# A change to a kernel

A Trainium2 kernel in raw Bass. Each change is traced through the code before it is run; then its result is given, and at the end why.

## The inputs

The reference program's inputs, by name, type and shape:

~~~text
x: float32 [4, 512, 128]
ctx_768: float32 [4, 154, 96]
mask_BxS_bf1: bool [4, 512]
mask_BxS2_bf1: bool [4, 154]
mask_BxS2_bk0: bool [4, 154]
g_xattn: float32 [4]
g_ffn: float32 [4]
L0_xattn_Wq: float32 [128, 128]
L0_xattn_Wk: float32 [96, 128]
L0_xattn_Wv: float32 [96, 128]
L0_xattn_W_film_in: float32 [128, 256]
L0_xattn_b_film_in: float32 [256]
L0_xattn_W_film_out: float32 [128, 256]
L0_xattn_b_film_out: float32 [256]
L0_xattn_g_norm_in: float32 [128]
L0_xattn_b_norm_in: float32 [128]
L0_xattn_g_norm_out: float32 [128]
L0_xattn_b_norm_out: float32 [128]
L0_xattn_g_ffn: float32 [128]
L0_xattn_b_ffn: float32 [128]
L0_xattn_W1: float32 [128, 512]
L0_xattn_b1: float32 [512]
L0_xattn_W2: float32 [512, 128]
L0_xattn_b2: float32 [128]
L0_xattn_log_dt: float32 [128]
L0_xattn_A_re: float32 [128, 64]
L0_xattn_A_im: float32 [128, 64]
L0_xattn_C_re: float32 [128, 64]
L0_xattn_C_im: float32 [128, 64]
L0_xattn_D_skip: float32 [128]
L0_xattn_mod_gate: float32 []
L0_ffn_weight: float32 [128, 128]
L0_ffn_ln_gamma: float32 [128]
L0_ffn_ln_beta: float32 [128]
L1_xattn_ln_x_g: float32 [96]
L1_xattn_ln_x_b: float32 [96]
L1_xattn_ln_l_g: float32 [128]
L1_xattn_ln_l_b: float32 [128]
L1_xattn_qn_g: float32 [64]
L1_xattn_kn_g: float32 [64]
L1_xattn_Wq: float32 [128, 128]
L1_xattn_Wkv: float32 [256, 96]
L1_xattn_Wlkv: float32 [256, 128]
L1_xattn_Wo: float32 [128, 128]
L1_xattn_bo: float32 [128]
L1_ffn_router_w: float32 [64, 128]
L1_ffn_correction_bias: float32 [64]
L1_ffn_up_w: float32 [64, 128, 64]
L1_ffn_down_w: float32 [64, 64, 128]
L1_ffn_shared_up_w: float32 [128, 256]
L1_ffn_shared_down_w: float32 [256, 128]
L2_xattn_Wq: float32 [128, 1024]
L2_xattn_Wk: float32 [96, 1024]
L2_xattn_Wv: float32 [96, 1024]
L2_xattn_Wo: float32 [1024, 128]
L2_xattn_bo: float32 [128]
L2_ffn_router_w: float32 [128, 64]
L2_ffn_shared_gate_w: float32 [128, 64]
L2_ffn_shared_up_w: float32 [128, 64]
L2_ffn_shared_down_w: float32 [64, 128]
L2_ffn_expert_gate_k: float32 [64, 128, 64]
L2_ffn_expert_up_k: float32 [64, 128, 64]
L2_ffn_expert_down_k: float32 [64, 64, 128]
L3_xattn_Wq: float32 [128, 1024]
L3_xattn_Wk: float32 [96, 1024]
L3_xattn_Wv: float32 [96, 1024]
L3_xattn_Wout: float32 [1024, 128]
L3_xattn_bout: float32 [128]
L3_ffn_Wg: float32 [128, 8]
L3_ffn_bg: float32 [8]
L3_ffn_W1: float32 [8, 128, 512]
L3_ffn_b1: float32 [8, 512]
L3_ffn_W2: float32 [8, 512, 128]
L3_ffn_b2: float32 [8, 128]
~~~

## The kernel

This version passes the check below. Parts that the changes do not touch are left out, as marked.

~~~python
import concourse.bass as bass
from concourse import mybir
from contextlib import ExitStack
FP32 = mybir.dt.float32
BF16 = mybir.dt.bfloat16
U8 = mybir.dt.uint8
ALU = mybir.AluOpType
ACT = mybir.ActivationFunctionType
AX = mybir.AxisListType
BATCH, SEQ, DIM = 4, 512, 128
KEYS, CDIM = 154, 96
PART = 128
TOKENS = BATCH * SEQ
TILES = TOKENS // PART
BLOCKS = TOKENS // 512
# ... lines 16 to 25 left out
class Chain:
    def __init__(self, eng, sem):
        self.eng, self.sem, self.n = eng, sem, 0
# ... lines 29 to 31 left out
    def wait(self):
        if self.n:
            self.eng.wait_ge(self.sem, self.n)
    def clear(self):
# ... lines 36 to 41 stand in the diff
            return ctx.enter_context(nc.sbuf_tensor(name, shape, dt))
        self.x = sb("x_tokens", [PART, TILES, DIM])
        self.xn = sb("x_norm", [PART, TILES, DIM])
# ... lines 45 to 50 left out
        self.semaphores = []
    def semaphore(self, nc, name):
        self.semaphores.append(nc.alloc_semaphore(name=name))
        return self.semaphores[-1]
    def clear_semaphores(self, nc):
        share = lambda n: self.semaphores[n::4]
# ... lines 57 to 73 left out
        for s in self.semaphores:
            nc.release_semaphore(s)
        self.semaphores = []
# ... lines 77 to 88 left out
def setup(nc, m, a):
    with ExitStack() as ctx:
        sem = lambda n: m.semaphore(nc, n)
# ... lines 92 to 136 left out
def norm(nc, m, name, src, eps, dst, turned_to=None, T_scale=None, T_bias=None):
    with ExitStack() as ctx:
        sb = lambda n, s: ctx.enter_context(nc.sbuf_tensor(f"{name}_{n}", s, FP32))
        sem = lambda n: m.semaphore(nc, f"{name}_{n}")
# ... lines 141 to 180 left out
    half = rest["half"]
# ... lines 182 to 193 left out
    def __init__(self, kind, layer, prefix, experts, norm_eps=1e-5):
        self.kind, self.layer, self.prefix, self.experts = kind, layer, prefix, experts
        self.hidden = 4096 // experts
        self.rows = PART
def moe(nc, m, a, mix):
    E, kind, p = mix.experts, mix.kind, mix.prefix
    CHUNKS, SLOTS = 32, 4
    TURNS = CHUNKS // SLOTS
    with ExitStack() as ctx:
        sb = lambda n, s, dt=FP32: ctx.enter_context(nc.sbuf_tensor(f"{p}_{n}", s, dt))
        sem = lambda n: m.semaphore(nc, f"{p}_{n}")
# ... lines 205 to 209 left out
        up = sb("up", [DIM, SLOTS, PART])
        up2 = sb("up2", [DIM, SLOTS, PART]) if kind == "swiglu" else None
        down = sb("down", [PART, SLOTS, DIM])
        bias = sb("hidden_bias", [PART, CHUNKS + SLOTS]) if kind == "gelu" else None
        bias_now = sb("hidden_bias_now", [PART, SLOTS]) if kind == "gelu" else None
# ... lines 215 to 221 left out
        w_in, w_used = [sem(f"w_in{j}") for j in range(SLOTS)], sem("w_used")
        h_ready, share_ready = sem("h_ready"), sem("share_ready")
        act_ready, act2_ready, hid_ready, hid_used = sem("act_ready"), sem("act2_ready"), sem("hid_ready"), sem("hid_used")
        first_h, first_act, first_used = sem("first_h"), sem("first_act"), sem("first_used")
        acc_kept, y_turned, x_added = sem("acc_kept"), sem("y_turned"), sem("x_added")
        first_in = sem("first_in")
        bias_set = sem("bias_set")
        LOADS = 3 if kind == "swiglu" else 2
        FIRST_LOADS = {"relu2": 2, "swiglu": 3, "gelu": 2}[kind]
        first_relu = sem("first_relu")
        def up_rows(c, turn, j):
            if kind == "relu2":
                return [a[p + "_up_w"][bass.ds(c * 2, 2)].rearrange("e h i -> h e i")]
            if kind == "swiglu":
# ... lines 236 to 238 left out
        if kind == "relu2":
            down_all = a[p + "_down_w"].rearrange("e i h -> (e i) h")
        elif kind == "swiglu":
# ... lines 242 to 244 left out
        SHARED = {"relu2": [PART, PART], "swiglu": [64], "gelu": []}[kind]
        if SHARED:
            s_up = sb("shared_up", [DIM, len(SHARED), SHARED[0]])
            s_up2 = sb("shared_up2", [DIM, 1, 64]) if kind == "swiglu" else None
            s_down = sb("shared_down", [SHARED[0], len(SHARED), DIM])
        else:
            s_down = sb("bias_down", [8, DIM])
# ... lines 252 to 257 stand in the diff
                elif kind == "swiglu":
                    sp.dma_start(s_up[:, 0, :], a[p + "_shared_gate_w"]).then_inc(first_in, 16)
                    sp.dma_start(s_up2[:, 0, :], a[p + "_shared_up_w"]).then_inc(first_in, 16)
                    sp.dma_start(s_down[:, 0, :], a[p + "_shared_down_w"]).then_inc(first_in, 16)
                else:
                    sp.dma_start(s_down[:], a[p + "_b2"]).then_inc(first_in, 16)
                    sp.dma_start(bias[:, 0:CHUNKS], a[p + "_b1"]).then_inc(first_in, 16)
                def load(j, turn):
                    c = turn * SLOTS + j
                    for w, rows in zip((up, up2), up_rows(c, turn, j)):
                        sp.dma_start(w[:, j, :].rearrange("p (e i) -> p e i", e=rows.shape[1]), rows).then_inc(w_in[j], 16)
                    sp.dma_start(down[:, j, :], down_all[bass.ds(c * PART, PART), :]).then_inc(w_in[j], 16)
                for j in range(SLOTS):
# ... lines 271 to 279 stand in the diff
            @block.tensor
            def _(pe):
                pe.wait_ge(first_in, 16 * FIRST_LOADS)
                if kind == "gelu":
                    for t in range(BLOCKS):
                        pe.matmul(ps_acc[:, t, :], s_down[:], share32[0:8, t * BLOCK:(t + 1) * BLOCK], start=True, stop=False,
                                  skip_group_check=True)
                else:
                    n = 0
                    for s, width in enumerate(SHARED):
                        for t in range(BLOCKS):
                            if n >= 2 or (kind == "swiglu" and n):
                                pe.wait_ge(first_act, n - 1 if kind == "relu2" else n)
                            rhs = m.xt[:, t * BLOCK:(t + 1) * BLOCK]
                            if kind == "relu2":
# ... lines 295 to 302 left out
                def products(it, k, ahead):
                    j, t = divmod(k, BLOCKS)
                    n = it * UNITS + k
                    rhs = m.xt[:, t * BLOCK:(t + 1) * BLOCK]
                    if t == 0:
# ... lines 308 to 324 stand in the diff
                                   start=True, stop=only)
                    if not only:
                        mm = pe.matmul(ps_m[:, k % 2, :], spread[0:64, at], share_low[:, t * BLOCK:(t + 1) * BLOCK],
                                       start=False, stop=True)
                    mm.then_inc(share_ready, 1)
                products(0, 0, 0)
                with pe.Fori(0, TURNS) as it:
                    for k in range(UNITS):
                        j, t = divmod(k, BLOCKS)
                        if k + 1 < UNITS:
# ... lines 335 to 341 stand in the diff
                for t in range(BLOCKS):
                    pe.wait_ge(acc_kept, t + 1)
                    if t >= 2:
                        pe.wait_ge(x_added, t - 1)
                    for at in range(PER_BLOCK):
                        i = t * PER_BLOCK + at
                        mm = pe.transpose(ps_h[:, t % 2, at * PART:(at + 1) * PART], y[:, i * PART:(i + 1) * PART], m.ident[:])
                    mm.then_inc(y_turned, 1)
            @block.scalar
            def _(act):
                n = 0
                for s, width in enumerate(SHARED):
                    for t in range(BLOCKS):
                        act.wait_ge(first_h, n + 1)
                        if kind == "relu2":
                            nc.scalar.activation(act_a[:, n % 2, :], ps_h[:, n % 2, :], ACT.Relu).then_inc(first_relu, 1)
# ... lines 358 to 366 left out
                if kind == "relu2":
                    act.wait_ge(first_act, n)
                with act.Fori(0, TURNS) as it:
                    for k in range(UNITS):
# ... lines 371 to 387 stand in the diff
                                act.wait_ge(bias_set, it * SLOTS + j + 2)
# ... lines 389 to 395 stand in the diff
                if kind == "swiglu":
                    for n in range(BLOCKS):
                        dve.wait_ge(first_relu, n + 1)
                        if n >= 2:
                            dve.wait_ge(first_used, n - 1)
# ... lines 401 to 403 left out
                elif kind == "relu2":
                    dve.wait_ge(first_used, 2 * BLOCKS)
                if kind == "gelu":
                    dve.memset(bias[:, CHUNKS:], 0.0).then_inc(bias_set, 1)
                    dve.wait_ge(first_in, 16 * FIRST_LOADS)
                    dve.wait_ge(bias_set, 1)
                    for j in range(SLOTS - 1):
                        dve.tensor_copy(bias_now[:, j:j + 1], bias[:, j:j + 1]).then_inc(bias_set, 1)
                    dve.tensor_copy(bias_now[:, SLOTS - 1:], bias[:, SLOTS - 1:SLOTS]).then_inc(bias_set, 1)
                with dve.Fori(0, TURNS) as it:
# ... lines 414 to 441 stand in the diff
                            j = k // BLOCKS
                            dve.tensor_scalar(bias_now[:, j:j + 1], bias[:, bass.ds(it * SLOTS + (SLOTS + j), 1)], 1.0, None,
                                              ALU.mult).then_inc(bias_set, 1)
                for t in range(BLOCKS):
                    dve.wait_ge(y_turned, t + 1)
                    rows = m.x[:, t * PER_BLOCK:(t + 1) * PER_BLOCK, :].rearrange("p t d -> p (t d)")
                    dve.scalar_tensor_tensor(rows, ps_h[:, t % 2, :], m.gate[:, LAYERS + mix.layer:LAYERS + mix.layer + 1],
                                             rows, ALU.mult, ALU.add).then_inc(x_added, 1)
def route(nc, m, a, mix, share, share_low, share32, spread):
    E, kind, p = mix.experts, mix.kind, mix.prefix
    ROWS = mix.rows
    with ExitStack() as ctx:
        sb = lambda n, s, dt=FP32: ctx.enter_context(nc.sbuf_tensor(f"{p}_r_{n}", s, dt))
        sem = lambda n: m.semaphore(nc, f"{p}_r_{n}")
# ... lines 456 to 464 left out
        half = sb("half", [PART, TILES, E], BF16)
# ... lines 466 to 472 left out
        rowsT = sb("router_rows", [64, DIM]) if kind == "relu2" else None
        with nc.Block() as block:
            @block.sync
            def _(sp):
                if kind == "relu2":
                    sp.dma_start(rowsT[:], a[p + "_router_w"]).then_inc(router_in, 16)
                    sp.dma_start(offset[:], a[p + "_correction_bias"].rearrange("(o e) -> o e", o=1).to_broadcast([PART, E])).then_inc(offset_in, 16)
                elif kind == "swiglu":
# ... lines 481 to 512 left out
            def _(pe):
                pe.wait_ge(router_in, 16)
                if kind == "relu2":
# ... lines 516 to 543 left out
            def _(dve):
# ... lines 545 to 566 left out
                if kind == "relu2":
# ... lines 568 to 593 left out
                elif kind == "swiglu":
# ... lines 595 to 643 left out
def attention_tables(nc, m, a, at, keysT, values):
    p, H, DH, G = at.prefix, at.heads, at.head_dim, at.G
    GROUPS = H // 4
    with ExitStack() as ctx:
        sb = lambda n, s: ctx.enter_context(nc.sbuf_tensor(f"{p}_pre_{n}", s, FP32))
        sem = lambda n: m.semaphore(nc, f"{p}_pre_{n}")
# ... lines 650 to 761 left out
def attention_tokens(nc, m, at, keysT, values):
    p, G, U = at.prefix, at.G, at.units
    TURNS, UNITS = TILES // 2, 2 * U
    WIDTH = UNIT // G
    with ExitStack() as ctx:
        sb = lambda n, s: ctx.enter_context(nc.sbuf_tensor(f"{p}_{n}", s, FP32))
        sem = lambda n: m.semaphore(nc, f"{p}_{n}")
# ... lines 769 to 779 left out
        tile_ready, s_ready, less_ready, prob_ready = sem("tile_ready"), sem("s_ready"), sem("less_ready"), sem("prob_ready")
        share_ready, scaled_ready, t_ready, t_kept = sem("share_ready"), sem("scaled_ready"), sem("t_ready"), sem("t_kept")
        pv_done, x_added = sem("pv_done"), sem("x_added")
        grouped = lambda v: v.rearrange("p (g k) -> p g k", g=G)
        with nc.Block() as block:
            @block.tensor
            def _(pe):
                def scores(turn, k):
                    if k >= UNITS:
                        turn, k = turn + 1, k - UNITS
                    half, u = divmod(k, U)
                    base = u * UNIT if G == 1 else (u * BATCH + turn // 2) * UNIT
                    if u == 0:
# ... lines 793 to 796 left out
                scores(0, 0)
                scores(0, 1)
                with pe.Fori(0, TURNS) as it:
# ... lines 800 to 806 stand in the diff
                            rows = PART if c < 4 else ULAST
                            out = ps_a[:, k % 2, c * PART:(c + 1) * PART] if c < 4 else ps_b[0:ULAST, 0:PART]
                            if G == 1:
# ... lines 810 to 812 left out
                        mm.then_inc(t_ready, 1)
                        pe.wait_ge(prob_ready, n + 1)
# ... lines 815 to 821 stand in the diff
                            v = values[0:rows, bass.ds(base + c, 1), :].rearrange("k o d -> k (o d)")
                            mm = pe.matmul(ps_o[:, 0:DIM], probT[0:rows, k % 2, c, :], v,
# ... lines 824 to 826 left out
            def _(act):
                with act.Fori(0, TURNS) as it:
                    for k in range(UNITS):
# ... lines 830 to 837 stand in the diff
                                                       bias=less[:, k % 2, g:g + 1], accum_out=total[:, k % 2, g:g + 1])
                        ins.then_inc(prob_ready, 1)
            @block.vector
            def _(dve):
                def fetch(tile, half):
                    dve.tensor_scalar(tile_x[:, half, :], m.xt[:, bass.ds(tile * PART, PART)], 1.0, None,
                                      ALU.mult).then_inc(tile_ready, 1)
                def maxima(n, k):
                    dve.wait_ge(s_ready, n + 1)
# ... lines 847 to 851 left out
                with dve.Fori(0, TURNS) as it:
                    for k in range(UNITS):
# ... lines 854 to 865 stand in the diff
                        if u == U - 1:
                            dve.wait_ge(pv_done, n + 1)
                            rows = m.x[:, bass.ds(it * 2 + half, 1), :].rearrange("p o d -> p (o d)")
                            dve.scalar_tensor_tensor(rows, ps_o[:, 0:DIM], m.gate[:, at.layer:at.layer + 1], rows,
# ... lines 870 to 879 stand in the diff
                                               ALU.mult).then_inc(scaled_ready, 1)
                        else:
                            pool.tensor_tensor(grouped(scaled[:, k % 2, :]), grouped(prob[:, k % 2, :]),
                                               share[:, k % 2, :].unsqueeze(2).to_broadcast([PART, G, WIDTH]),
                                               ALU.mult).then_inc(scaled_ready, 1)
# ... lines 885 to 901 left out
def latent_context(nc, m, a, kT, v, masked):
    R, N = CTX_CHUNK, 2 * BATCH
    with ExitStack() as ctx:
        sb = lambda n, s, dt=FP32: ctx.enter_context(nc.sbuf_tensor(f"latc_{n}", s, dt))
        sem = lambda n: m.semaphore(nc, f"latc_{n}")
# ... lines 907 to 993 left out
def latent_projections(nc, m, a, kT, v, qT, masked):
    with ExitStack() as ctx:
        sb = lambda n, s, dt=FP32: ctx.enter_context(nc.sbuf_tensor(f"latq_{n}", s, dt))
        sem = lambda n: m.semaphore(nc, f"latq_{n}")
# ... lines 998 to 1076 left out
def latent_tokens(nc, m, kT, v, qT, masked):
    U, TURNS, UNITS = 2, TILES // 2, 4
    keys = kT[:].rearrange("p b k -> p (b k)")
    with ExitStack() as ctx:
        sb = lambda n, s: ctx.enter_context(nc.sbuf_tensor(f"lata_{n}", s, FP32))
        sem = lambda n: m.semaphore(nc, f"lata_{n}")
# ... lines 1083 to 1090 left out
        names = ("tile_ready", "s_ready", "mask_added", "less_ready", "prob_ready", "share_ready", "t_ready", "t_kept", "pv_done", "o_kept")
        tile_ready, s_ready, mask_added, less_ready, prob_ready, share_ready, t_ready, t_kept, pv_done, o_kept = (sem(n) for n in names)
        CUT = [(c * PART, PART) for c in range(LAT_CHUNKS)] + [(SEQ, CTX_CHUNK), (SEQ + CTX_CHUNK, CTX_CHUNK)]
        with nc.Block() as block:
            @block.tensor
            def _(pe):
                def scores(turn, k):
                    if k >= UNITS:
                        turn, k = turn + 1, k - UNITS
                    half, u = divmod(k, U)
                    if u == 0:
                        pe.wait_ge(tile_ready, turn * 2 + half + 1)
# ... lines 1103 to 1108 left out
                with pe.Fori(0, TURNS) as it:
                    for k in range(UNITS):
                        n = it * UNITS + k
                        half, u = divmod(k, U)
                        pe.wait_ge(prob_ready, n + 1)
                        for c, (at, rows) in enumerate(CUT):
                            out = ps_a[:, k % 2, c * PART:(c + 1) * PART] if c < 4 else ps_b[0:rows, (c - 4) * PART:(c - 3) * PART]
                            mm = pe.transpose(out, prob[:, k % 2, at:at + rows], m.ident[:])
                        mm.then_inc(t_ready, 1)
# ... lines 1118 to 1136 stand in the diff
            def _(dve):
                def fetch(tile, half):
                    dve.tensor_scalar(tile_q[:, half, :, :].rearrange("p h t -> p (h t)"), qT[:, bass.ds(tile * (2 * PART), 2 * PART)],
                                      1.0, None, ALU.mult).then_inc(tile_ready, 1)
                def maxima(n, k, turn):
                    dve.wait_ge(s_ready, n + 1)
                    part = ps_s[:, k % 2, SEQ:L1_KEYS]
# ... lines 1144 to 1150 left out
                with dve.Fori(0, TURNS) as it:
                    for k in range(UNITS):
                        n = it * UNITS + k
# ... lines 1154 to 1171 stand in the diff
def latent_output(nc, m, a):
    with ExitStack() as ctx:
        sb = lambda n, s: ctx.enter_context(nc.sbuf_tensor(f"lato_{n}", s, FP32))
        sem = lambda n: m.semaphore(nc, f"lato_{n}")
        w, bias = sb("w", [DIM, DIM]), sb("bias", [PART, DIM])
        w_in, steps, turned, kept, y_ready, x_added = (sem(n) for n in ("w_in", "steps", "turned", "kept", "y_ready", "x_added"))
# ... lines 1178 to 1180 left out
        with nc.Block() as block:
# ... lines 1182 to 1204 left out
            def _(dve):
# ... lines 1206 to 1212 left out
                for t in range(BLOCKS):
                    rows = m.x[:, 4 * t:4 * t + 4, :].rearrange("p t d -> p (t d)")
                    dve.wait_ge(y_ready, t + 1)
                    dve.scalar_tensor_tensor(rows, ps_y[:, t, :], gate, rows, ALU.mult, ALU.add).then_inc(x_added, 1)
def ternary(nc, m, a):
    QB, EPS, ROUND = 128.0, 1e-5, 1.5 * 2.0 ** 23
    with ExitStack() as ctx:
        sb = lambda n, s: ctx.enter_context(nc.sbuf_tensor(f"tern_{n}", s, FP32))
        sem = lambda n: m.semaphore(nc, f"tern_{n}")
# ... lines 1222 to 1224 left out
        w_in, steps, rows_done, all_done, w_ready, x_ready, y_ready, x_added = (sem(n) for n in ("w_in", "steps", "rows_done", "all_done", "w_ready", "x_ready", "y_ready", "x_added"))
        ps_y = ctx.enter_context(nc.psum_tensor("tern_ps_y", [PART, 4, BLOCK], FP32))
        with nc.Block() as block:
# ... lines 1228 to 1238 left out
            def _(dve):
# ... lines 1240 to 1259 left out
                for t in range(BLOCKS):
                    rows = m.x[:, 4 * t:4 * t + 4, :].rearrange("p t d -> p (t d)")
                    dve.wait_ge(y_ready, t + 1)
                    dve.scalar_tensor_tensor(rows, ps_y[:, t, :], factor[:], rows, ALU.mult, ALU.add).then_inc(x_added, 1)
# ... lines 1264 to 1292 left out
def film_tables(nc, m, a, keysT, values, masked, weight):
    H = L0_HEADS
    with ExitStack() as ctx:
        sb = lambda n, s, dt=FP32: ctx.enter_context(nc.sbuf_tensor(f"filmt_{n}", s, dt))
        sem = lambda n: m.semaphore(nc, f"filmt_{n}")
# ... lines 1298 to 1374 left out
def film_tokens(nc, m, keysT, values, masked, weight, mod):
    H, W = L0_HEADS, L0_HEADS * KEYS
    keys = keysT[:].rearrange("p b k -> p (b k)")
    with ExitStack() as ctx:
        sb = lambda n, s: ctx.enter_context(nc.sbuf_tensor(f"filma_{n}", s, FP32))
        sem = lambda n: m.semaphore(nc, f"filma_{n}")
# ... lines 1381 to 1389 left out
        ps_f = ctx.enter_context(nc.psum_tensor("filma_ps_f", [PART, BLOCK], FP32))
        names = ("tile_ready", "s_ready", "s_kept", "steps", "top_ready", "e_ready", "share_ready", "left_ready", "prob_ready", "t_ready", "t_kept", "f_ready", "f_kept", "zeroed")
        tile_ready, s_ready, s_kept, steps, top_ready, e_ready, share_ready, left_ready, prob_ready, t_ready, t_kept, f_ready, f_kept, zeroed = (sem(n) for n in names)
        with nc.Block() as block:
            @block.tensor
            def _(pe):
                def scores(turn, h):
                    if h >= 2:
                        turn, h = turn + 1, h - 2
                    n = turn * 2 + h
                    pe.wait_ge(tile_ready, n + 1)
                    base = (turn // 2) * W
                    pe.matmul(ps_s[:, h, 0:BLOCK], tile_x[:, h, :], keys[:, bass.ds(base, BLOCK)], start=True, stop=True)
                    pe.matmul(ps_s[:, h, BLOCK:W], tile_x[:, h, :], keys[:, bass.ds(base + BLOCK, W - BLOCK)], start=True, stop=True).then_inc(s_ready, 1)
                scores(0, 0)
# ... lines 1405 to 1422 stand in the diff
                            mm = pe.matmul(ps_f[:], probT[0:rows, c, :], v[0:rows], start=(c == 0), stop=(c == 1))
                        mm.then_inc(f_ready, 1)
            @block.scalar
            def _(act):
                act.wait_ge(zeroed, 2)
                nc.scalar.activation(e_top[:, 0, 0:1], total[:, 0, 0:1], ACT.Exp).then_inc(e_ready, 1)
                with act.Fori(0, TILES // 2) as it:
# ... lines 1430 to 1438 stand in the diff
                            nc.scalar.activation(e_all[:, h, cols], score[:, h, cols], ACT.Exp, scale=L0_SCALE, bias=bias)
                            nc.scalar.activation(e_rest[:, h, cols], rest[:, h, cols], ACT.Exp, scale=L0_SCALE, bias=bias)
# ... lines 1441 to 1461 stand in the diff
            def _(dve):
# ... lines 1463 to 1476 stand in the diff
                dve.memset(ps_f[:], 0.0).then_inc(zeroed, 1)
                dve.wait_ge(zeroed, 2)
                c = Chain(dve, steps)
                fetch(0, 0)
                fetch(1, 1)
                with dve.Fori(0, TILES // 2) as it:
# ... lines 1483 to 1493 stand in the diff
                                cols = slice(g * KEYS, (g + 1) * KEYS)
                                src = (score if r == 0 else rest)[:, h, cols]
                                c.did(dve.max(top[:, h, g, 8 * r:8 * r + 8], src))
# ... lines 1497 to 1509 left out
def state_kernel(nc, m, a, kernel_dram):
    S = STATES
    with ExitStack() as ctx:
        sb = lambda n, s, dt=FP32: ctx.enter_context(nc.sbuf_tensor(f"ssmk_{n}", s, dt))
        sem = lambda n: m.semaphore(nc, f"ssmk_{n}")
# ... lines 1515 to 1520 left out
        cosy, siny, half, th = sb("cosy", [PART, DIM]), sb("siny", [PART, DIM]), sb("half", [PART, DIM]), sb("th", [PART, DIM])
# ... lines 1522 to 1534 left out
        with nc.Block() as block:
# ... lines 1536 to 1570 left out
            def _(dve):
                c = Chain(dve, steps)
                step = lambda ins: (c.did(ins), c.wait())
                tt = lambda out, a0, a1, op: step(dve.tensor_tensor(out, a0, a1, op))
# ... lines 1575 to 1589 left out
                tt(dt_row[:], dt_row[:], two_n[:].bitcast(FP32), ALU.mult)
                dve.wait_ge(params_in, 32)
                step(dve.tensor_scalar(turns[:], ai, 1.0 / (2 * 3.141592653589793), None, ALU.mult))
                tt(turns[:], turns[:], dt_row[:], ALU.mult)
# ... lines 1594 to 1597 left out
                tt(cang[:], across(turns[:], COARSE), along(coarse_l, COARSE), ALU.mult)
                step(reduced(csin[:], coarse[:], cang[:], 0.0))
                reduced(ccos[:], coarse[:], cang[:], 0.25).then_inc(dve_ready, 1)
                tt(angle[:], across(turns[:], FINE), along(fine_l, FINE), ALU.mult)
# ... lines 1602 to 1606 left out
                tt(th[:], th[:], tmp[:], ALU.mult)
                step(dve.tensor_scalar(th[:], th[:], 2.0, None, ALU.mult))
                tt(wr[:], th[:], cosy[:], ALU.mult)
                tt(half[:], half[:], half[:], ALU.mult)
                step(dve.scalar_tensor_tensor(wr[:], half[:], -2.0, wr[:], ALU.mult, ALU.add))
                step(dve.scalar_tensor_tensor(wi[:], th[:], 1.0, siny[:], ALU.add, ALU.mult))
                tt(den[:], ar, ar, ALU.mult)
                tt(tmp[:], ai, ai, ALU.mult)
                tt(den[:], den[:], tmp[:], ALU.add)
                step(dve.reciprocal(den[:], den[:]))
                tt(qr[:], wr[:], ar, ALU.mult)
                tt(tmp[:], wi[:], ai, ALU.mult)
                tt(qr[:], qr[:], tmp[:], ALU.add)
                tt(qr[:], qr[:], den[:], ALU.mult)
                tt(qi[:], wi[:], ar, ALU.mult)
                tt(tmp[:], wr[:], ai, ALU.mult)
                tt(qi[:], qi[:], tmp[:], ALU.subtract)
                tt(qi[:], qi[:], den[:], ALU.mult)
                tt(wr[:], cr, qr[:], ALU.mult)
                tt(tmp[:], ci, qi[:], ALU.mult)
                tt(wr[:], wr[:], tmp[:], ALU.subtract)
                tt(wi[:], cr, qi[:], ALU.mult)
                tt(tmp[:], ci, qr[:], ALU.mult)
                tt(wi[:], wi[:], tmp[:], ALU.add)
# ... lines 1631 to 1636 left out
                tt(ccos[:], ccos[:], across(c1[:], COARSE), ALU.mult)
                tt(csin[:], csin[:], across(c2[:], COARSE), ALU.mult)
                tt(ccos[:], ccos[:], csin[:], ALU.add)
                tt(coarse[:], ccos[:], cmag[:], ALU.mult)
# ... lines 1641 to 1650 left out
def state_space(nc, m, a, kernel_dram, u, mod, z):
    with ExitStack() as ctx:
        sb = lambda n, s, dt=FP32: ctx.enter_context(nc.sbuf_tensor(f"conv_{n}", s, dt))
        sem = lambda n: m.semaphore(nc, f"conv_{n}")
# ... lines 1655 to 1766 left out
def feed_forward(nc, m, a, z):
    CH = 4
    with ExitStack() as ctx:
        sb = lambda n, s, dt=FP32: ctx.enter_context(nc.sbuf_tensor(f"ff_{n}", s, dt))
        sem = lambda n: m.semaphore(nc, f"ff_{n}")
# ... lines 1772 to 1777 left out
        UNITS = BLOCKS * CH
# ... lines 1779 to 1827 left out
def add_out(nc, m, z):
    with ExitStack() as ctx:
        steps = m.semaphore(nc, "addout_steps")
# ... lines 1831 to 1867 left out
L1_FFN = Mixture("relu2", 1, "L1_ffn", 64)
L2_FFN = Mixture("swiglu", 2, "L2_ffn", 64)
# ... lines 1870 to 1935 left out
    half = np.arange(SEQ) + 0.5
# ... lines 1937 to 1952 left out
~~~

## The check

Each version is built for the chip and then run in the instruction-level simulator with its race detector on. The run must end, and the outputs must be finite and agree with the reference within bounds. A version can fail by a data race, a semaphore race, a deadlock, NaN or inf, wrong values, a read of memory that it has not written, or a refusal by the build. The simulator fills memory that was never written with NaN and refuses most reads of bytes that still belong to an earlier tile.

## Change 1, to the kernel above

~~~diff
--- before.py
+++ after.py
@@ -36,6 +36,10 @@
         self.wait()
         self.eng.sem_clear(self.sem)
         self.n = 0
+START = 1
+def start(eng, *semaphores):
+    for s in semaphores:
+        eng.sem_inc(s, START)
 class Memory:
     def __init__(self, nc, ctx):
         def sb(name, shape, dt=FP32):
@@ -252,6 +256,7 @@
         with nc.Block() as block:
             @block.sync
             def _(sp):
+                start(sp, act_ready, act2_ready, hid_ready, hid_used, w_used)
                 if kind == "relu2":
                     sp.dma_start(s_up[:], a[p + "_shared_up_w"].rearrange("h (c i) -> h c i", i=PART)).then_inc(first_in, 16)
                     sp.dma_start(s_down[:], a[p + "_shared_down_w"].rearrange("(c i) h -> i c h", i=PART)).then_inc(first_in, 16)
@@ -271,9 +276,9 @@
                     load(j, 0)
                 with sp.Fori(0, TURNS - 1) as it:
                     for j in range(SLOTS):
-                        sp.wait_ge(w_used, it * SLOTS + j + 1)
+                        sp.wait_ge(w_used, it * SLOTS + j + 1 + START)
                         load(j, it + 1)
-                sp.wait_ge(w_used, (TURNS - 1) * SLOTS + 1)
+                sp.wait_ge(w_used, (TURNS - 1) * SLOTS + 1 + START)
                 load(0, 0)
                 sp.wait_ge(w_in[0], 16 * LOADS * (TURNS + 1))
             UNITS = SLOTS * BLOCKS
@@ -308,17 +313,17 @@
                         pe.wait_ge(w_in[j], (it + 1) * (16 * LOADS))
                     if kind == "swiglu":
                         if ahead != 0:
-                            pe.wait_ge(act_ready, n)
+                            pe.wait_ge(act_ready, n + START)
                         pe.matmul(ps_h[:, 0, :], up[:, j, :], rhs, start=True, stop=True).then_inc(h_ready, 1)
                         if ahead != 0:
-                            pe.wait_ge(act2_ready, n)
+                            pe.wait_ge(act2_ready, n + START)
                         pe.matmul(ps_h[:, 1, :], up2[:, j, :], rhs, start=True, stop=True).then_inc(h_ready, 1)
                     else:
                         if ahead != 0:
-                            pe.wait_ge(act_ready, n - 1)
+                            pe.wait_ge(act_ready, n - 1 + START)
                         pe.matmul(ps_h[:, k % 2, :], up[:, j, :], rhs, start=True, stop=True).then_inc(h_ready, 1)
                     if ahead != 0:
-                        pe.wait_ge(hid_ready, n - 1)
+                        pe.wait_ge(hid_ready, n - 1 + START)
                     at = bass.ds((it * SLOTS + j) * PART, PART)
                     only = E != 64
                     mm = pe.matmul(ps_m[:, k % 2, :], spread[:, at], share[:, t * BLOCK:(t + 1) * BLOCK],
@@ -335,7 +340,7 @@
                             products(it, k + 1, 1)
                         else:
                             products(it + 1, 0, 1)
-                        pe.wait_ge(hid_ready, it * UNITS + k + 1)
+                        pe.wait_ge(hid_ready, it * UNITS + k + 1 + START)
                         mm = pe.matmul(ps_acc[:, t, :], down[:, j, :], hidden[:, k % 2, :], start=False, stop=False,
                                        skip_group_check=True)
                         mm.then_inc(w_used if t == BLOCKS - 1 else hid_used, 1)
@@ -371,17 +376,17 @@
                         n = it * UNITS + k
                         if kind == "swiglu":
                             act.wait_ge(h_ready, it * (2 * UNITS) + 2 * k + 1)
-                            act.wait_ge(act2_ready, it * UNITS + max(k - 1, 0))
+                            act.wait_ge(act2_ready, it * UNITS + max(k - 1, 0) + START)
                             nc.scalar.activation(act_a[:, k % 2, :], ps_h[:, 0, :], ACT.Silu).then_inc(act_ready, 1)
                         elif kind == "relu2":
-                            act.wait_ge(act2_ready, it * UNITS + max(k - 1, 0))
+                            act.wait_ge(act2_ready, it * UNITS + max(k - 1, 0) + START)
                             act.wait_ge(h_ready, n + 1)
                             nc.scalar.activation(act_a[:, k % 2, :], ps_h[:, k % 2, :], ACT.Relu).then_inc(act_ready, 1)
-                            act.wait_ge(act_ready, n + 1)
-                            act.wait_ge(hid_ready, it * UNITS + max(k - 1, 0))
+                            act.wait_ge(act_ready, n + 1 + START)
+                            act.wait_ge(hid_ready, it * UNITS + max(k - 1, 0) + START)
                             nc.scalar.activation(act_b[:, k % 2, :], act_a[:, k % 2, :], ACT.Square).then_inc(act2_ready, 1)
                         else:
-                            act.wait_ge(hid_ready, it * UNITS + max(k - 1, 0))
+                            act.wait_ge(hid_ready, it * UNITS + max(k - 1, 0) + START)
                             act.wait_ge(h_ready, n + 1)
                             j = k // BLOCKS
                             if k % BLOCKS == 0:
@@ -389,7 +394,7 @@
                             nc.scalar.activation(act_b[:, k % 2, :], ps_h[:, k % 2, :], ACT.Gelu,
                                                  bias=bias_now[:, j:j + 1]).then_inc(act_ready, 1)
                 for t in range(BLOCKS):
-                    act.wait_ge(w_used, CHUNKS)
+                    act.wait_ge(w_used, CHUNKS + START)
                     nc.scalar.activation(y[:, t * BLOCK:(t + 1) * BLOCK], ps_acc[:, t, :], ACT.Copy).then_inc(acc_kept, 1)
             @block.vector
             def _(dve):
@@ -414,28 +419,28 @@
                     for k in range(UNITS):
                         n = it * UNITS + k
                         if kind == "swiglu":
-                            dve.wait_ge(act_ready, n + 1)
+                            dve.wait_ge(act_ready, n + 1 + START)
                             dve.wait_ge(h_ready, it * (2 * UNITS) + 2 * k + 2)
-                            dve.wait_ge(hid_ready, it * UNITS + max(k - 1, 0))
+                            dve.wait_ge(hid_ready, it * UNITS + max(k - 1, 0) + START)
                             dve.tensor_tensor(act_b[:, k % 2, :], act_a[:, k % 2, :], ps_h[:, 1, :],
                                               ALU.mult).then_inc(act2_ready, 1)
-                            dve.wait_ge(act2_ready, n + 1)
+                            dve.wait_ge(act2_ready, n + 1 + START)
                         elif kind == "relu2":
-                            dve.wait_ge(act2_ready, n + 1)
+                            dve.wait_ge(act2_ready, n + 1 + START)
                         else:
-                            dve.wait_ge(act_ready, n + 1)
+                            dve.wait_ge(act_ready, n + 1 + START)
                         dve.wait_ge(share_ready, n + 1)
                         before = k - 2
                         if before >= 0:
                             tj, tt = divmod(before, BLOCKS)
                             if tt == BLOCKS - 1:
-                                dve.wait_ge(w_used, it * SLOTS + tj + 1)
+                                dve.wait_ge(w_used, it * SLOTS + tj + 1 + START)
                             else:
-                                dve.wait_ge(hid_used, it * (UNITS - SLOTS) + tj * (BLOCKS - 1) + tt + 1)
+                                dve.wait_ge(hid_used, it * (UNITS - SLOTS) + tj * (BLOCKS - 1) + tt + 1 + START)
                         elif k == 0:
-                            dve.wait_ge(hid_used, it * (UNITS - SLOTS))
+                            dve.wait_ge(hid_used, it * (UNITS - SLOTS) + START)
                         else:
-                            dve.wait_ge(w_used, it * SLOTS)
+                            dve.wait_ge(w_used, it * SLOTS + START)
                         dve.tensor_tensor(hidden[:, k % 2, :], act_b[:, k % 2, :], ps_m[:, k % 2, :],
                                           ALU.mult).then_inc(hid_ready, 1)
                         if kind == "gelu" and k % BLOCKS == BLOCKS - 1:
@@ -800,7 +805,7 @@
                     for k in range(UNITS):
                         n = it * UNITS + k
                         half, u = divmod(k, U)
-                        pe.wait_ge(scaled_ready, n + 1)
+                        pe.wait_ge(scaled_ready, n + 1 + START)
                         if G == 1:
                             pe.wait_ge(prob_ready, n + 1)
                         for c in range(UCHUNKS):
@@ -815,7 +820,7 @@
                         scores(it, k + 2)
                         pe.wait_ge(t_kept, it * (2 * UNITS) + (2 * k + 2))
                         if u == 0:
-                            pe.wait_ge(x_added, it * 2 + half)
+                            pe.wait_ge(x_added, it * 2 + half + START)
                         base = u * UCHUNKS if G == 1 else (u * BATCH + it // 2) * UCHUNKS
                         for c in range(UCHUNKS):
                             rows = PART if c < 4 else ULAST
@@ -830,8 +835,8 @@
                         n = it * UNITS + k
                         act.wait_ge(less_ready, n + 1)
                         if G == 1:
-                            act.wait_ge(t_ready, it * UNITS + max(k - 1, 0))
-                        act.wait_ge(scaled_ready, it * UNITS + max(k - 1, 0))
+                            act.wait_ge(t_ready, it * UNITS + max(k - 1, 0) + START)
+                        act.wait_ge(scaled_ready, it * UNITS + max(k - 1, 0) + START)
                         for g in range(G):
                             cols = slice(g * WIDTH, (g + 1) * WIDTH)
                             ins = nc.scalar.activation(prob[:, k % 2, cols], ps_s[:, k % 2, cols], ACT.Exp,
@@ -854,12 +859,12 @@
                         n = it * UNITS + k
                         half, u = divmod(k, U)
                         dve.wait_ge(prob_ready, n + 1)
-                        dve.wait_ge(scaled_ready, it * UNITS + max(k - 1, 0))
+                        dve.wait_ge(scaled_ready, it * UNITS + max(k - 1, 0) + START)
                         dve.reciprocal(share[:, k % 2, :], total[:, k % 2, :]).then_inc(share_ready, 1)
                         if u == U - 1:
                             dve.wait_ge(s_ready, n + 1)
                             fetch(it * 2 + 2 + half, half)
-                        dve.wait_ge(t_ready, n + 1)
+                        dve.wait_ge(t_ready, n + 1 + START)
                         dve.tensor_copy(probT[:, k % 2, 0:4, :], ps_a[:, k % 2, :].rearrange("p (c t) -> p c t", c=4)).then_inc(t_kept, 1)
                         dve.tensor_copy(probT[0:ULAST, k % 2, 4, :], ps_b[0:ULAST, 0:PART]).then_inc(t_kept, 1)
                         maxima(n + 2, k)
@@ -870,10 +875,11 @@
                                                      ALU.mult, ALU.add).then_inc(x_added, 1)
             @block.gpsimd
             def _(pool):
+                start(pool, x_added, t_ready, scaled_ready)
                 with pool.Fori(0, TURNS) as it:
                     for k in range(UNITS):
                         n = it * UNITS + k
-                        pool.wait_ge(t_ready, it * UNITS + max(k - 1, 0))
+                        pool.wait_ge(t_ready, it * UNITS + max(k - 1, 0) + START)
                         pool.wait_ge(share_ready, n + 1)
                         if G == 1:
                             pool.tensor_tensor(scaled[:, k % 2, :], m.ident[:], share[:, k % 2, :].to_broadcast([PART, PART]),
@@ -1118,19 +1124,20 @@
                         scores(it, k + 2)
                         pe.wait_ge(t_kept, it * (2 * UNITS) + (2 * k + 2))
                         if u == 0:
-                            pe.wait_ge(o_kept, it * 4 + 2 * half)
+                            pe.wait_ge(o_kept, it * 4 + 2 * half + START)
                         for c, (at, rows) in enumerate(CUT):
                             values = v[0:rows, bass.ds((it // 2) * 6 + c, 1), u * 64:(u + 1) * 64].rearrange("k o d -> k (o d)")
                             mm = pe.matmul(ps_o[:, u * 64:(u + 1) * 64], probT[0:rows, k % 2, c, :], values, start=(c == 0), stop=(c == 5))
                         mm.then_inc(pv_done, 1)
             @block.scalar
             def _(act):
+                start(act, t_ready, o_kept, share_ready)
                 with act.Fori(0, TURNS) as it:
                     for k in range(UNITS):
                         n = it * UNITS + k
                         act.wait_ge(less_ready, n + 1)
-                        act.wait_ge(t_ready, it * UNITS + max(k - 1, 0))
-                        act.wait_ge(share_ready, it * UNITS + max(k - 1, 0))
+                        act.wait_ge(t_ready, it * UNITS + max(k - 1, 0) + START)
+                        act.wait_ge(share_ready, it * UNITS + max(k - 1, 0) + START)
                         nc.scalar.activation(prob[:, k % 2, :], ps_s[:, k % 2, 0:L1_KEYS], ACT.Exp, bias=less[:, k % 2:k % 2 + 1],
                                              accum_out=total[:, k % 2:k % 2 + 1]).then_inc(prob_ready, 1)
             @block.vector
@@ -1154,18 +1161,18 @@
                         half, u = divmod(k, U)
                         dve.wait_ge(prob_ready, n + 1)
                         if u == 0:
-                            dve.wait_ge(o_kept, it * 4 + 2 * half)
+                            dve.wait_ge(o_kept, it * 4 + 2 * half + START)
                         dve.reciprocal(share[:, k % 2:k % 2 + 1], total[:, k % 2:k % 2 + 1]).then_inc(share_ready, 1)
                         if u == U - 1:
                             dve.wait_ge(s_ready, n + 1)
                             fetch(it * 2 + 2 + half, half)
-                        dve.wait_ge(t_ready, n + 1)
+                        dve.wait_ge(t_ready, n + 1 + START)
                         dve.tensor_copy(probT[:, k % 2, 0:4, :], ps_a[:, k % 2, :].rearrange("p (c t) -> p c t", c=4)).then_inc(t_kept, 1)
                         dve.tensor_copy(probT[0:CTX_CHUNK, k % 2, 4:6, :], ps_b[0:CTX_CHUNK, 0:2 * PART].rearrange("p (c t) -> p c t", c=2)).then_inc(t_kept, 1)
                         maxima(n + 2, k, it if k < 2 else it + 1)
                         if u == U - 1:
                             dve.wait_ge(pv_done, n + 1)
-                            dve.wait_ge(share_ready, n + 1)
+                            dve.wait_ge(share_ready, n + 1 + START)
                             for h in range(2):
                                 out = m.xn[:, bass.ds(it * 2 + half, 1), h * 64:(h + 1) * 64].rearrange("p o d -> p (o d)")
                                 dve.tensor_scalar(out, ps_o[:, h * 64:(h + 1) * 64], share[:, h:h + 1], None, ALU.mult).then_inc(o_kept, 1)
@@ -1405,18 +1412,18 @@
                 with pe.Fori(0, TILES // 2) as it:
                     for h in range(2):
                         n = it * 2 + h
-                        pe.wait_ge(s_kept, n)
+                        pe.wait_ge(s_kept, n + START)
                         scores(it, h + 1)
-                        pe.wait_ge(prob_ready, n + 2)
-                        pe.wait_ge(t_kept, n)
+                        pe.wait_ge(prob_ready, n + 2 + START)
+                        pe.wait_ge(t_kept, n + START)
                         for c in range(2):
                             for g in range(H):
                                 cols = slice(g * KEYS + c * CTX_CHUNK, g * KEYS + (c + 1) * CTX_CHUNK)
                                 mm = pe.matmul(ps_t[0:CTX_CHUNK, c * PART:(c + 1) * PART], prob[:, h, cols], m.ident[:],
                                                start=(g == 0), stop=(g == H - 1))
                         mm.then_inc(t_ready, 1)
-                        pe.wait_ge(t_kept, n + 1)
-                        pe.wait_ge(f_kept, n + 1)
+                        pe.wait_ge(t_kept, n + 1 + START)
+                        pe.wait_ge(f_kept, n + 1 + START)
                         for c in range(2):
                             v = values[:, bass.ds((it // 2) * 2 + c, 1), :].rearrange("k o n -> k (o n)")
                             rows = CTX_CHUNK + 1 - c
@@ -1430,9 +1437,9 @@
                     for h in range(2):
                         n = it * 2 + h
                         act.wait_ge(top_ready, n + 1)
-                        act.wait_ge(prob_ready, n)
-                        act.wait_ge(share_ready, n)
-                        act.wait_ge(e_ready, n + 1)
+                        act.wait_ge(prob_ready, n + START)
+                        act.wait_ge(share_ready, n + START)
+                        act.wait_ge(e_ready, n + 1 + START)
                         for g in range(H):
                             cols = slice(g * KEYS, (g + 1) * KEYS)
                             bias = less[:, h, g:g + 1]
@@ -1441,21 +1448,22 @@
                             ins = nc.scalar.activation(e_top[:, g, :], top[:, h, g, :], ACT.Exp, scale=L0_SCALE, bias=bias,
                                                        accum_out=total[:, h, g:g + 1])
                         ins.then_inc(e_ready, 1)
-                        act.wait_ge(t_ready, n + 1)
-                        act.wait_ge(f_ready, n)
+                        act.wait_ge(t_ready, n + 1 + START)
+                        act.wait_ge(f_ready, n + START)
                         nc.scalar.activation(probT[0:CTX_CHUNK, :, :].rearrange("k c t -> k (c t)"), ps_t[0:CTX_CHUNK, 0:2 * PART],
                                              ACT.Copy).then_inc(t_kept, 1)
             @block.gpsimd
             def _(pool):
+                start(pool, s_kept, t_kept, prob_ready, share_ready, f_ready, e_ready, t_ready, f_kept)
                 pool.memset(probT[:], 1.0).then_inc(prob_ready, 1)
                 with pool.Fori(0, TILES // 2) as it:
                     for h in range(2):
                         n = it * 2 + h
-                        pool.wait_ge(t_ready, it * 2)
-                        pool.wait_ge(e_ready, n + 2)
+                        pool.wait_ge(t_ready, it * 2 + START)
+                        pool.wait_ge(e_ready, n + 2 + START)
                         pool.tensor_tensor(prob[:, h, :], e_all[:, h, :], e_rest[:, h, :], ALU.subtract).then_inc(left_ready, 1)
                         pool.wait_ge(left_ready, n + 1)
-                        pool.wait_ge(share_ready, n + 2)
+                        pool.wait_ge(share_ready, n + 2 + START)
                         p3 = prob[:, h, :].rearrange("p (g k) -> p g k", g=H)
                         pool.tensor_tensor(p3, p3, share[:, h, :].unsqueeze(2).to_broadcast([PART, H, KEYS]), ALU.mult).then_inc(prob_ready, 1)
             @block.vector
@@ -1463,14 +1471,14 @@
                 def fetch(tile, half):
                     dve.tensor_scalar(tile_x[:, half, :], m.xt[:, bass.ds(tile * PART, PART)], 1.0, None, ALU.mult).then_inc(tile_ready, 1)
                 def use_sums(n, h):
-                    dve.wait_ge(e_ready, n + 1)
-                    dve.wait_ge(prob_ready, n)
+                    dve.wait_ge(e_ready, n + 1 + START)
+                    dve.wait_ge(prob_ready, n + START)
                     c.did(dve.reciprocal(share[:, h, :], total[:, h, :]))
                     c.wait()
                     dve.tensor_tensor(share[:, h, :], share[:, h, :], weight[:, bass.ds(n, 1)].to_broadcast([PART, H]),
                                       ALU.mult).then_inc(share_ready, 1)
                 def store(n):
-                    dve.wait_ge(f_ready, n)
+                    dve.wait_ge(f_ready, n + START)
                     dve.tensor_scalar(mod[:, bass.ds(n, 1), :].rearrange("p o n -> p (o n)"), ps_f[:], 1.0, None,
                                       ALU.mult).then_inc(f_kept, 1)
                 dve.memset(total[:], 1.0).then_inc(zeroed, 1)
@@ -1483,11 +1491,11 @@
                     for h in range(2):
                         n = it * 2 + h
                         dve.wait_ge(s_ready, n + 1)
-                        dve.wait_ge(e_ready, n)
+                        dve.wait_ge(e_ready, n + START)
                         s3 = score[:, h, :].rearrange("p (g k) -> p g k", g=H)
                         dve.tensor_tensor(s3, ps_s[:, h, 0:W].rearrange("p (g k) -> p g k", g=H),
                                           masked[:, bass.ds(it // 2, 1), :].to_broadcast([PART, H, KEYS]), ALU.add).then_inc(s_kept, 1)
-                        dve.wait_ge(s_kept, n + 1)
+                        dve.wait_ge(s_kept, n + 1 + START)
                         fetch(n + 2, h)
                         for r in range(TOP // 8):
                             for g in range(H):
~~~

### Trace

1. The hunks, in order.
 - Globals: `START = 1` and `start(eng, *semaphores)`, one `sem_inc` per name.
 - `moe`, sync: `start(sp, act_ready, act2_ready, hid_ready, hid_used, w_used)`; the `w_used` waits of sync go up by one.
 - `moe`, tensor, scalar, vector: waits on those five go up by one.
 - `attention_tokens`: `start(pool, x_added, t_ready, scaled_ready)`; waits on the three go up by one on four engines.
 - `latent_tokens`: `start(act, t_ready, o_kept, share_ready)`; same shift.
 - `film_tokens`: `start(pool, s_kept, t_kept, prob_ready, share_ready, f_ready, e_ready, t_ready, f_kept)`; same shift.
 - No buffer, bank, shape or index changes.

2. What must hold. Each started semaphore now has one more increment, its start. A wait for START + v keeps its old meaning if the start increment is included whenever the threshold is met. A threshold below start plus all possible early increments is met by whichever arrives first, unless the other incrementer is ordered behind the start. The Trainium skill's architecture page says that engines run in parallel and synchronize only through semaphores, so the order of two engines' increments needs a wait. The phases are gone through for that below.

3. `moe`, relu2. Does scalar increment `act_ready` before sync's start? Scalar's first wait in the loop is `act2_ready >= 0 + 1`. Only scalar increments `act2_ready` otherwise, later, so the 1 is sync's, and sync issues `act_ready` before it. Tensor at k = 0 calls `products(0, 1, 1)`: `act_ready >= 1`, `hid_ready >= 1`. Both are met by the starts: scalar's increment lies behind the start. For `hid_ready`, scalar's `Square` waits `hid_ready >= 1` before raising `act2_ready`, and vector raises `hid_ready` only after `act2_ready >= 2`. That closes.

4. `moe`, `hid_used` and `w_used`. Vector at k = 0 waits `hid_used >= 1`; tensor's first `hid_used` increment follows `hid_ready >= 2`, thus vector's k = 0. At k = 1 vector waits `w_used >= 1`; tensor's first `w_used` increment is at k = 3 (BLOCKS = 4), after `hid_ready >= 5`, which needs vector's k = 1. A middle trip, it = 3: k = 0 waits 3*12 + 1 = 37, k = 1 waits 13. Last: `w_used >= 33` before the `Copy`; 32 from tensor plus the start gives 33. The extra `products(TURNS, 0, 1)` has n = 128 and waits `act_ready >= 128`, against 129 reached. Counts agree.

5. `moe`, swiglu and gelu. Swiglu scalar waits `act2_ready >= 1` before its first `act_ready`; vector raises `act2_ready` only after `act_ready >= 2`, and waits `hid_ready >= 1`, which only vector raises later. Gelu scalar waits `hid_ready >= 1`, issued by sync after `act_ready`; vector raises `hid_ready` after `act_ready >= 2`. Both close. The shared-expert sections as printed use `first_*` semaphores; their omitted lines are not judged. Clearing between phases is in lines left out.

6. `attention_tokens`. Pool starts `x_added`, `t_ready`, `scaled_ready`, then works. Pool's own `scaled_ready` increments come from `tensor_tensor` instructions behind the start. Tensor raises `t_ready` after `scaled_ready >= 2`, hence behind all three starts. Vector raises `x_added` after `t_ready >= 2`. So `t_ready >= 1` for pool and scalar at k = 0 and 1, `scaled_ready >= 1` for vector and `x_added >= 1` for tensor all mean the start. Middle trip, it = 3, half 1: `x_added >= 8`, being 7 tiles plus the start. It closes.

7. `latent_tokens`. Scalar starts three, then raises `prob_ready` by its first `Exp`. Tensor raises `t_ready` and vector raises `share_ready` only after `prob_ready >= 1`; vector raises `o_kept` later still. At k = 2, `o_kept >= 0 + 2 + 1 = 3`, two copies plus the start; at it = 7, half 1: 31 = 30 + 1. It closes, since the starting engine is also the gate.

8. `film_tokens`, `e_ready`. Are its other increments behind the start here too? Scalar runs, before its loop:
 `act.wait_ge(zeroed, 2)`
 `nc.scalar.activation(e_top[:, 0, 0:1], ...).then_inc(e_ready, 1)`
 `zeroed` is raised by vector's two `memset`s, `total` and `ps_f`. No pool instruction stands before those, so nothing printed orders this priming increment against pool's `start`, where `e_ready` comes sixth.
 Vector at n = 0 waits `dve.wait_ge(e_ready, n + START)`, that is `e_ready >= 1`. Two increments of one each, from two unordered engines, can meet it. Before the change that threshold was 0.

9. Does an earlier wait of vector close this? Before it vector waits `zeroed >= 2` (its own) and `s_ready >= 1`, from tensor. Tensor's `scores(0, 0)` waits only `tile_ready >= 1`, raised by vector's `fetch(0, 0)`. Pool is in none of that chain. Scalar's own `e_ready >= 2` and pool's `e_ready >= 2 + 1` come after the priming increment and do not order it. So the ambiguity stays open on the printed lines.

10. What follows. If the priming increment passes vector, vector writes `score` and raises `s_kept`, possibly before pool's `s_kept` start is ordered with it. Tensor's `s_kept >= 1` at n = 0 then also has two possible sources. The values need not suffer: at n = 0 no earlier use of `score` exists and tensor's `scores(0, 1)` goes to `ps_s[:, 1]`. No hang follows, as totals still reach every threshold, for instance `e_ready >= 2` with one from each.

11. The rest of `film_tokens`. `prob_ready >= 1` for scalar is the start, since pool's `memset` increment follows on the same engine. Scalar enters its first activations after `share_ready >= 1` and `e_ready >= 2`, so `t_kept` is behind its start. `f_kept >= 2` for tensor needs start and store both. Pool's `t_ready >= 1` at it = 0 is its own start. `f_ready >= 1` for a `store(0)` is met by the start, tensor's being later; the line that calls `store` is left out.

12. Weighing. `moe`, `attention_tokens` and `latent_tokens` close by a gate between the start and each other incrementer. `film_tokens` has an incrementer, the priming activation, that no gate covers, and vector's `e_ready >= 1` accepts either source. That holds in program structure whatever the timing, so a race detector should report it as a semaphore race. Data, values and termination look sound otherwise. The forecast is a semaphore race on `e_ready`, with `s_kept` following from it.

Verdict before the run: it fails with a semaphore race (chance of passing: 10 in 100).

### Result

The version failed with a semaphore race.

~~~text
SemaphoreRace: DVE (I-9299) waits for semaphore $145 filma_e_ready >= 1, which can be met by Pool (I-862) (incremented it to 1) and also by Activation (I-801) (incremented it to 2): on hardware the wait may pass after either.
~~~

## Trying a fix

Step 8 found this: filma_e_ready >= 1 on DVE (I-9299) accepts Pool's start (I-862) or Activation's priming increment (I-801). The repair tried here orders I-801 behind I-862; a wait on scalar before the priming activation supplies that and makes all e_ready increments one sequence.

~~~diff
--- before.py
+++ after.py
@@ -1433,4 +1433,5 @@
             def _(act):
                 act.wait_ge(zeroed, 2)
+                act.wait_ge(e_ready, START)
                 nc.scalar.activation(e_top[:, 0, 0:1], total[:, 0, 0:1], ACT.Exp).then_inc(e_ready, 1)
                 with act.Fori(0, TILES // 2) as it:
~~~

With the new wait, only Pool's start can supply the first e_ready count, so vector's wait also places its s_kept increment behind that start. Pool issues its starts without waiting, so no cycle arises, and no count changes. The f_kept start comes after e_ready's, but tensor's f_kept >= 2 needs both it and the first store. The remaining risk is a hidden race in another phase or left-out line; the printed gates there close. Chance of passing: 88 in 100.

The patched version passed the check.

The pass confirms that, with the priming activation behind Pool's start, no race is reported and every threshold is still met; the patched version was not run on a chip. The patch cures the fault and keeps every start and shifted wait of the change. It gives up the freedom of the priming activation to run before Pool's first six starts. The printed code shows no other place that needs the same wait.

## Why change 1 failed

The deciding rule, that one threshold must not be reachable by either of two unordered increments, comes from the message. The original kernel waited for 0 there, and every printed `e_ready` increment was scalar's.

On a chip the wait may pass after either, as the message says. By the printed code that looks harmless: the wait stands for the old 0, and both scalar's `e_ready >= 2` and vector's `s_kept >= 2` at n = 0 still need pool's starts. Not run.

The trace in hindsight. The forecast was right, by the right cause. Step 8 decided it, by finding the priming activation outside every pool gate; step 9 confirmed that vector's earlier waits do not order it. Recounted: UNITS 16, TURNS 8, 37, 13, 33, 128 against 129, 8 and 31 all hold.

Step 10's second ambiguity, tensor's `s_kept >= 1`, is not named by the message. The patched version lacks it: vector's `e_ready >= 1` now needs pool's start of `e_ready`, which pool issues after that of `s_kept`, so vector's own increment of `s_kept` comes later. Step 11 rested partly on the left-out call of `store`, and step 5 set aside unprinted lines.

The failing run settled the `e_ready` doubt but said nothing of the starts in the other phases. The patched version kept those as they were and passed, which agrees with the gates found in steps 3 to 7.

To carry over. When a start increment shifts a semaphore's thresholds, check each other incrementer, priming instructions before the loop included, for an order behind that start; a wait for the start before the first such increment gives that order, and so does issuing the start first on the engine that makes all the other increments. An increment without that order is still safe for a wait that counts both it and the start, as tensor's `f_kept >= 2` does, or for a wait that it is ordered after.
